# A change to a kernel

A Trainium2 kernel in raw Bass. Each change is traced through the code before it is run; then its result is given, and at the end why.

## The inputs

From the reference program:

~~~python
kernel_name = 'mk_conv_seq_d2_conv_nhwc256_r4_bc0e19'
~~~

The reference program's inputs, by name, type and shape:

~~~text
x: float32 [16, 56, 56, 64]
L0_conv_gamma: float32 [64]
L0_conv_beta: float32 [64]
L1_conv_n1_g: float32 [64]
L1_conv_n1_b: float32 [64]
L1_conv_n2_g: float32 [64]
L1_conv_n2_b: float32 [64]
L1_conv_w1: float32 [2, 8, 8, 8]
L1_conv_b1: float32 [2, 8, 8]
L1_conv_w2: float32 [2, 8, 8, 8]
L1_conv_b2: float32 [2, 8, 8]
L1_conv_mw1: float32 [64, 256]
L1_conv_mb1: float32 [256]
L1_conv_mw2: float32 [256, 64]
L1_conv_mb2: float32 [64]
~~~

## The kernel

This version passes the check below. Parts that the changes do not touch are left out, as marked.

~~~python
from contextlib import ExitStack
import numpy as np
import concourse.bass as bass
from concourse import mybir
F32 = mybir.dt.float32
F32R = mybir.dt.float32r
I32 = mybir.dt.int32
ALU = mybir.AluOpType
ACT = mybir.ActivationFunctionType
AX_X = mybir.AxisListType.X
B, H, W, C = 16, 56, 56, 64
N_TOK = B * H * W
NB = 8
BS = C // NB
HID = 4 * C
KF = H // 2 + 1
PAIRS = B // 2
ROWS = 2 * H
FREE = W * C
WP = W // 2
CH = C // 2
KR = 2 * KF
KHP = (KF + 1) // 2
SPEC = KF * KF
EPS_COV, EPS_LN, LAM = 1e-3, 1e-5, 0.01
# ... lines 26 to 31 left out
BANK_X, BANK_M, BANK_HID = 0, 3, 4
# ... lines 33 to 42 left out
    B_READERS[L1 + _k] = ("dve",)
def b_done(who, k):
# ... lines 45 to 50 stand in the diff
    for k, b in enumerate(banks):
        out.append((last[b], k <= last[b] and b not in banks[:k]))
# ... lines 53 to 59 stand in the diff
for _s in range(SLICES):
    C_ORDER += [("hid", _s, m, v) for m in range(2) for v in range(2)]
# ... lines 62 to 70 left out
C_BANK = [BANK_HID + 2 * what[2] + what[3] if what[0] == "hid" else BANK_M for what in C_ORDER]
C_BEFORE = before_in_bank(C_BANK)
C_ACT_DONE = {what: n + 1 for n, what in enumerate(what for what in C_ORDER if what[0] != "out")}
# ... lines 74 to 81 stand in the diff
    at, out = 0, {}
    for name, n in cols.items():
# ... lines 84 to 86 left out
def build(nc, x, consts, params, out):
    c_at, c_n = offsets(CONST_COLS)
    p_at, p_n = offsets(PARAM_COLS)
    x_v = x.rearrange("(t b) h w c -> t (b h) (w c)", b=2)
    out_v = out.rearrange("(t b) h w c -> t (b h) (w c)", b=2)
    with ExitStack() as ctx:
        def sb(name, shape, dtype=F32):
            return ctx.enter_context(nc.sbuf_tensor(name, shape, dtype))
        def sem(name):
            return ctx.enter_context(nc.semaphore(name))
        cst = sb("cst", [128, c_n])
        prm = sb("prm", [128, p_n])
        def cc(name, rows=128):
            return cst[0:rows, c_at[name][0]:c_at[name][1]]
        def pp(name, rows=128):
            return prm[0:rows, p_at[name][0]:p_at[name][1]]
        ident = cc("ident")
        wy = sb("wy", [128, 128])
        w1s = sb("w1s", [128, 512])
        w2s = sb("w2s", [128, 256])
        mw1s = sb("mw1s", [128, HID])
        hbias = sb("hbias", [128, 2])
        b1_dc = sb("b1_dc", [128, 2])
        negm = sb("negm", [128, 1])
        CW = 130
        xin = sb("xin", [ROWS, FREE])
        ybuf = sb("ybuf", [ROWS, FREE])
# ... lines 114 to 117 left out
        xT = sb("xT", [128, WP * ROWS])
# ... lines 119 to 124 left out
        oslice = sb("oslice", [ROWS, 2, SW * C])
        layer2 = sb("layer2", [128, L2_BUFS, 512])
        clamped = sb("clamped", [128, L2_BUFS, 512])
# ... lines 128 to 150 stand in the diff
        mult = sb("mult", [C, 2])
# ... lines 152 to 169 stand in the diff
        norm1_step = sem("norm1_step")
        r_begun, h0_scaled, p_first, h_scaled = sem("r_begun"), sem("h0_scaled"), sem("p_first"), sem("h_scaled")
        shrunk, y_ready = sem("shrunk"), sem("y_ready")
        h_ready, r_ready = sem("h_ready"), sem("r_ready")
        n2_ready = sem("n2_ready")
        stored = [sem("stored0"), sem("stored1")]
        bank = [psum[:, j, :] for j in range(8)]
# ... lines 177 to 185 left out
        h_tok = h_nat.rearrange("p (j w h) -> p w j h", j=CH, h=2)
        def quarter(q, cols):
            return slice(q * WP // 4 * cols, (q + 1) * WP // 4 * cols)
        def bc(ap2, n):
            return ap2.unsqueeze(2).broadcast_to((ROWS, n, C))
        def row(name, n):
            return pp(name, ROWS).unsqueeze(1).broadcast_to((ROWS, n, C))
# ... lines 193 to 202 left out
        with nc.Block() as block:
            @block.sync
            def _(sp):
# ... lines 206 to 229 stand in the diff
                load(2)
                for i in range(1, PAIRS - 2):
                    sp.wait_ge(pe_a, (i + 1) * A_CHUNKS + 7)
# ... lines 233 to 238 left out
                sp.wait_ge(stored[0], 16 * 4 * PAIRS)
                sp.wait_ge(stored[1], 16 * 3 * PAIRS)
            @block.gpsimd
# ... lines 242 to 248 stand in the diff
                nc.gpsimd.memset(u_r[:], 0.0).then_inc(s_ones, 1)
                y4 = ybuf[:].rearrange("p (w j h) -> p w j h", j=CH, h=2)
                r4 = [t.rearrange("p (w j h) -> p w j h", j=CH, h=2) for t in rf]
                def scale_and_bias(i):
# ... lines 253 to 255 left out
                    pool.wait_ge(norm1_step, 4 * i + 4)
                    nc.gpsimd.tensor_tensor(h4, h4, g, ALU.mult).then_inc(h_scaled, 1)
                    pool.wait_ge(h_scaled, i)
                    nc.gpsimd.tensor_tensor(h4, h4, b, ALU.add).then_inc(h_ready, 1)
                def first_residual():
                    h4 = h_nat.rearrange("p (j w h) -> p j w h", j=CH, h=2)
                    y3, r3 = (t.rearrange("p (w c) -> p w c", c=C) for t in (ybuf[:], rf[0]))
                    pool.wait_ge(norm1_step, 4)
                    nc.gpsimd.tensor_tensor(r3, y3, row("b1", W), ALU.add).then_inc(r_begun, 1)
                    pool.wait_ge(pe_b, S2)
                    nc.gpsimd.tensor_tensor(h4, h4, pp("g1", ROWS).rearrange("p (j h) -> p j h", h=2).unsqueeze(2)
                                            .broadcast_to((ROWS, CH, W, 2)), ALU.mult).then_inc(h0_scaled, 1)
                    pool.wait_ge(r_begun, 1)
                    pool.wait_ge(h0_scaled, 1)
                    nc.gpsimd.tensor_tensor(r4[0], r4[0], h_tok, ALU.add).then_inc(r_ready, 1)
                def residual(i):
                    pool.wait_ge(h_ready, i)
                    for k in range(2):
# ... lines 274 to 276 left out
                        nc.gpsimd.tensor_tensor(r4[i % 2][:, ws], h_tok[:, ws], y4[:, ws], ALU.add).then_inc(r_ready, 1)
# ... lines 278 to 285 left out
                pool.wait_ge(s_prm, 16)
# ... lines 287 to 296 left out
            def _(dve):
# ... lines 298 to 303 left out
                def covariance_and_factor():
                    count = [0]
                    def link(ins, wait=True):
                        ins.then_inc(s_dve, 1)
                        count[0] += 1
                        if wait:
                            dve.wait_ge(s_dve, count[0])
                    dve.wait_ge(s_pilot, 1)
                    nc.vector.tensor_copy(pilot[:], pil).then_inc(s_pilot_sb, 1)
                    dve.wait_ge(s_pilot_sb, 1)
                    dve.wait_ge(s_ones, 3)
# ... lines 315 to 321 stand in the diff
                    def centre(t):
                        dve.wait_ge(s_x[t % 4], 16 * (t // 4) + (0 if t % 4 == 0 else 16))
                        if t >= 2:
                            dve.wait_ge(s_gram, t - 1)
                        centred(t, slice(0, WP * CW), slice(0, FREE)).then_inc(s_cent, 1)
                    for q in range(4):
# ... lines 328 to 373 stand in the diff
                            link(nc.vector.scalar_tensor_tensor(
                                ahead_v[:, k % 2:k % 2 + 1], row_k[:, 1:2], inv, cc("minus", C)[:, k:k + 1],
                                ALU.mult, ALU.mult), wait=False)
                        link(nc.vector.scalar_tensor_tensor(
                            mult[:, k % 2:k % 2 + 1], now[:, k:k + 1], inv, cc("below", C)[:, k:k + 1],
                            ALU.mult, ALU.mult))
# ... lines 380 to 405 stand in the diff
                        last = nc.vector.bn_stats(stats[:, w, :], src[:, w * C:(w + 1) * C])
                    return last
                def mean_rstd(i, ln, half=None):
                    count = [1]
                    ws = slice(0, W) if half is None else slice(WP * half, WP * half + WP)
                    def link(ins):
                        ins.then_inc(ln_step[ln], 1)
                        count[0] += 1
                        return count[0]
# ... lines 415 to 418 left out
                    mean, dev, var, rstd, t = (small[:, 5 * ln + j, ws] for j in range(5))
# ... lines 420 to 435 left out
                    return t[:, k * WP * C:(k + 1) * WP * C].rearrange("p (w c) -> p w c", c=C)
                def multiply_rstd(i, k):
# ... lines 438 to 444 stand in the diff
                            last.then_inc(ln_step[0], 1)
                def ln1_subtract(i, k):
                    ws = slice(k * WP, (k + 1) * WP)
                    if i == 1 and k == 0:
                        dve.wait_ge(r_ready, 1)
                    nc.vector.tensor_tensor(h_tok[:, ws], ybuf[:].rearrange("p (w j h) -> p w j h", j=CH, h=2)[:, ws],
                                            small[:, 0, ws].unsqueeze(2).unsqueeze(2).broadcast_to((ROWS, WP, CH, 2)),
                                            ALU.subtract).then_inc(norm1_step, 1)
                def ln1_rstd(i, k):
                    dve.wait_ge(norm1_step, norm_count(i, 2 * k + 1))
                    nc.vector.tensor_tensor(half_h(k), half_h(k),
                                            small[:, 3, k * WP:(k + 1) * WP].unsqueeze(1).unsqueeze(3).broadcast_to((ROWS, CH, WP, 2)),
                                            ALU.mult).then_inc(norm1_step, 1)
                def ln2(i):
                    mean_rstd(i, 1)
                    if i < PAIRS - 2:
                        ev_whiten(i + 2, [0])
                    for k in range(2):
                        multiply_rstd(i, k)
# ... lines 464 to 477 stand in the diff
                        for dst, src, bias in layer_1_parts(k):
                            last = nc.vector.tensor_scalar(dst, src, bias, 0.0, ALU.add, ALU.max)
                        last.then_inc(b_dve, 1)
                def ev_layer_2(i, cs):
                    for c in cs:
# ... lines 483 to 487 left out
                        nc.vector.tensor_tensor(
# ... lines 489 to 491 left out
                            ALU.add).then_inc(b_dve, 1)
# ... lines 493 to 506 left out
                def ev_inv_h(i, ks):
                    for k in ks:
# ... lines 509 to 513 left out
                        nc.vector.tensor_tensor(r, bank[B_BANK[FIN + k]][0:ROWS, 0:7 * C].rearrange("p (j w) -> p w j", w=WP),
                                                r, ALU.add).then_inc(b_dve, 1)
# ... lines 516 to 520 left out
                def step(i, ahead, behind):
# ... lines 522 to 531 left out
                    if behind:
# ... lines 533 to 536 left out
                            ln2_stats(i - 1, k)
# ... lines 538 to 543 stand in the diff
                           lambda: ev_layer_2(i, [2]), lambda: (ev_layer_2(i, [3]), next_(ln1_stats, [2])))
# ... lines 545 to 557 left out
                def last_mlp(i):
# ... lines 559 to 568 left out
                    for s in range(1, SLICES):
# ... lines 570 to 583 stand in the diff
                for i in range(1, PAIRS - 1):
                    step(i, True, True)
                step(PAIRS - 1, False, True)
                last_mlp(PAIRS - 1)
            @block.tensor
            def _(pe):
                def covariance():
# ... lines 591 to 624 stand in the diff
                        rows = elim[:, j % 2, k:k + C + 1]
                        pe.wait_ge(s_dve, DV_COV + 4 * j)
                        one = nc.tensor.matmul(rowk_ps[k % 2], ident[0:C, k:k + 1].broadcast_to((C, C)), rows,
                                               start=True, stop=(k == 0))
                        if k > 0:
                            pe.wait_ge(s_dve, DV_COV + 4 * j + 2)
# ... lines 631 to 638 stand in the diff
                    j, earlier = B_BEFORE[k]
# ... lines 640 to 650 left out
                def free_c(i, k):
# ... lines 652 to 659 left out
                        pe.wait_ge(c_act, i * C_ACT + C_ACT_DONE[C_ORDER[j]])
# ... lines 661 to 691 stand in the diff
                        pe.wait_ge(norm1_step, 4)
# ... lines 693 to 704 left out
                def dft_w(i):
                    pe.wait_ge(b_act, i * B_ACT + b_done("act", S2 - 1))
                    for k in range(8):
                        t = free_b(i, S2 + k)
                        for j in range(min(4, KF - 4 * k)):
                            last = nc.tensor.matmul(t[:, j * 4 * KF:(j + 1) * 4 * KF], u_r[0:ROWS, (4 * k + j) * 128:(4 * k + j + 1) * 128],
# ... lines 711 to 716 stand in the diff
                        a, z = L1_PARTS[part]
# ... lines 718 to 725 left out
                                    one.then_inc(pe_b, 1)
# ... lines 727 to 733 stand in the diff
                        for r in range(2):
                            last = nc.tensor.matmul(t[C * r:C * r + C, j * C:j * C + C], o_g[:, at:at + C],
                                                    w2s[:, 128 * half + C * r:128 * half + C * r + C],
# ... lines 737 to 743 left out
                            last = nc.tensor.matmul(t[:, j * 112:j * 112 + 112], y_v[:, 4 * k + j, :], cc("invw"),
                                                    start=True, stop=True)
# ... lines 746 to 754 left out
                            one = nc.tensor.matmul(t[d][0:ROWS, 0:7 * C], cc("invh")[rows, ROWS * m:ROWS * m + ROWS], g[rows],
                                                   start=(m == 0), stop=(m == 1))
# ... lines 757 to 803 left out
                def step(i, ahead, ahead2, behind):
# ... lines 805 to 822 left out
                    dft_w(i)
# ... lines 824 to 829 stand in the diff
                    pe.wait_ge(b_dve, i * B_DVE + b_done("dve", L2 - 1))
# ... lines 831 to 853 left out
                    if behind:
# ... lines 855 to 860 stand in the diff
                transpose_x(1, range(7))
                step(0, True, True, False)
                for i in range(1, PAIRS - 2):
# ... lines 864 to 872 left out
                turn_out(PAIRS - 1, SLICES - 1)
            @block.scalar
            def _(act):
# ... lines 876 to 882 stand in the diff
                        if i > 1 and k == 2:
# ... lines 884 to 888 left out
                def scaled_dft_w(k, n):
                    t = bank[B_BANK[S2 + k]][:, 0:n * 4 * KF].rearrange("p (k s h w) -> p s h k w", s=2, h=2, w=KF)
                    for h in range(2):
                        last = nc.scalar.activation(p_v[:, :, h, 4 * k:4 * k + n, :], t[:, :, h], ACT.Identity,
                                                    scale=pp("g1c")[:, h:h + 1])
                        if k == 0:
                            last.then_inc(p_first, 1)
                    if k == 0:
                        act.wait_ge(p_first, 2)
                        for h in range(2):
                            last = nc.scalar.activation(p_v[:, 0, h, 0, 0:1], t[:, 0, h, 0, 0:1], ACT.Identity,
                                                        bias=b1_dc[:, h:h + 1], scale=pp("g1c")[:, h:h + 1])
                    last.then_inc(b_act, 1)
                def ev_dft_w(i):
                    for k in range(8):
# ... lines 904 to 909 left out
                        nc.scalar.copy(p_v[:, :, :, 4 * k:4 * k + n, :].rearrange("p s h k w -> p (s h) k w"), t).then_inc(b_act, 1)
# ... lines 911 to 926 left out
                def gelu(i, s, m):
                    for v in range(2):
                        k = C_AT["hid", s, m, v]
                        act.wait_ge(pe_c, i * C_CHUNKS + k + 1)
                        nc.scalar.activation(hid[:, s % 2, m, v, :], bank[C_BANK[k]][:, 0:4 * ROWS], ACT.Gelu,
                                             bias=hbias[:, m:m + 1]).then_inc(c_act, 1)
                def ev_mlp_t(i, s):
                    k = C_AT["mlp", s]
                    act.wait_ge(pe_c, i * C_CHUNKS + k + 1)
                    nc.scalar.activation(mlp_t[:], bank[C_BANK[k]][:, 0:4 * ROWS], ACT.Identity,
                                         bias=pp("mb2")).then_inc(c_act, 1)
# ... lines 938 to 948 left out
                def step(i, ahead2, behind):
# ... lines 950 to 969 left out
                    slice_(3, first_inv_w)
# ... lines 971 to 983 stand in the diff
                step(PAIRS - 1, False, True)
                ev_mlp_t(PAIRS - 2, SLICES - 1)
                ev_n2(PAIRS - 1, 0)
                for s in range(SLICES):
                    mlp(PAIRS - 1, s, lambda j: None)
# ... lines 989 to 995 stand in the diff
    c = np.zeros((128, n), np.float32)
# ... lines 997 to 1001 left out
    f1 = np.zeros((2, H, KF, 2, 2))
# ... lines 1003 to 1006 left out
    f2 = np.zeros((W, 2, 2, 2, KF))
# ... lines 1008 to 1045 left out
def layout(i):
# ... lines 1047 to 1054 left out
    G = CH // BS
    w1 = i["L1_conv_w1"].reshape(2, 2, G, BS, BS)
    w2 = i["L1_conv_w2"].reshape(2, 2, G, BS, BS)
# ... lines 1058 to 1070 left out
    put("mw1", np.tile(mix(i["L1_conv_mw1"]), (2, 1)))
# ... lines 1072 to 1082 left out
    b1c = np.zeros((2, 2, CH, 2), np.float32)
# ... lines 1084 to 1086 left out
    put("g2", np.tile(mix(i["L1_conv_n2_g"]), 2).reshape(128, 1))
# ... lines 1088 to 1104 left out
~~~

## The check

Each version is built for the chip and then run in the instruction-level simulator with its race detector on. The run must end, and the outputs must be finite and agree with the reference within bounds. A version can fail by a data race, a semaphore race, a deadlock, NaN or inf, wrong values, a read of memory that it has not written, or a refusal by the build. The simulator fills memory that was never written with NaN and refuses most reads of bytes that still belong to an earlier tile.

## Change 1, to the kernel above

~~~diff
--- before.py
+++ after.py
@@ -45,6 +45,10 @@
     return sum(who in readers for readers in B_READERS[:k + 1])
 B_ACT, B_DVE = (b_done(who, B_CHUNKS - 1) for who in ("act", "dve"))
 X_BESIDE = {1: [[0], [], [1], []], 2: [[2], [], [3], []], 3: [[4], [5], [6], []]}
+def x_bank(i, k):
+    if i == 0:
+        return 5 + k % 2
+    return BANK_M if i == 1 and k % 2 == 1 else BANK_X
 def before_in_bank(banks):
     last = {b: k for k, b in enumerate(banks)}
     out = []
@@ -53,7 +57,10 @@
         last[b] = k
     return out
 B_BANK = [(1, 2, 4, 5, 6, 7)[k % 6] if k < L2 else 1 + k % 2 for k in range(B_CHUNKS)]
-FIRST_WHITEN = (0, 1, 2, 3, 0, 1, 2)
+FIRST_WHITEN = (0, 1, 2, 3, 4, 5, 6)
+Y0_DVE = 40
+WIDE = 4
+ORDER = (4, 0, 1, 2, 3, 5, 6, 7)
 WHITEN = (BANK_X,) * 5 + (1, 2)
 B_BEFORE = before_in_bank(B_BANK)
 C_ORDER = [("n2", 0)]
@@ -74,8 +81,8 @@
 C_ACT, C_DVE = len(C_ACT_DONE), SLICES
 def out_done(s):
     return s + 1
-CONST_COLS = {"f1": 2 * KR, "f2": 4 * KF, "invw": 112, "invh": 2 * ROWS, "mask1": 256, "mask2": 128,
-              "below": C, "minus": C, "ident": 128}
+CONST_COLS = {"ident": 128, "below": C, "minus": C, "f1": 2 * KR, "f2": 4 * KF, "invw": 112, "invh": 2 * ROWS,
+              "mask1": 256, "mask2": 128}
 PARAM_COLS = {"w1": 512, "w2": 256, "mw1": HID, "mw2": 2 * C, "beta": C, "g1": C, "b1": C, "mb2": 1,
               "fb2": 128, "gamma": 1, "g2": 1, "b2": 1, "fb1": 2, "mb1": 2, "g1c": 2, "b1c": 2}
 def offsets(cols):
@@ -128,23 +135,29 @@
         stats = sb("stats", [ROWS, W, 6])
         small = sb("small", [ROWS, 10, W])
         psum = ctx.enter_context(nc.psum_tensor("psum", [128, 8, 512], F32))
-        s_cst, s_prm, s_x = sem("s_cst"), sem("s_prm"), [sem(f"s_x{j}") for j in range(4)]
+        s_ident, s_cst, s_prm, s_x = sem("s_ident"), sem("s_cst"), sem("s_prm"), [sem(f"s_x{j}") for j in range(4)]
         s_ones, s_pilot, s_pilot_sb = sem("s_ones"), sem("s_pilot"), sem("s_pilot_sb")
         s_cent, s_gram = sem("s_cent"), sem("s_gram")
         s_first, s_cent_part = [sem(f"s_first{q}") for q in range(4)], sem("s_cent_part")
+        s_last = [sem(f"s_last{q}") for q in range(4)]
         s_dve, s_pe = sem("s_dve"), sem("s_pe")
-        gram = psum[:, 0, 0:CW]
-        pil = psum[:, 1, 0:C]
-        row_ps = psum[0:1, 2, 0:C]
-        outer_ps = psum[0:C, 3, 0:C]
-        mcol_ps = psum[:, 4, 0:1]
+        s_negm, s_mw1, s_b1, s_beta, x0_ready, s_mlp_ps, s_mlp, s_masked = (sem(n) for n in ("s_negm", "s_mw1", "s_b1", "s_beta", "x0_ready", "s_mlp_ps", "s_mlp", "s_masked"))
+        h0_shift, h0_sub = sem("h0_shift"), sem("h0_sub")
+        gram = psum[:, 7, 0:CW]
+        pil = psum[:, 6, 0:C]
+        row_ps = psum[0:1, 6, 64:64 + C]
+        outer_ps = psum[0:C, 7, 256:256 + C]
+        mcol_ps = psum[:, 7, 320:321]
         rowk_ps = [psum[0:C, 5 + j, 0:C + 1] for j in range(2)]
         wt_ps = psum[0:C, 7, 0:C]
-        hb_ps = psum[:, 4, 8:10]
-        mwm_ps = psum[:, 4, 128:128 + HID]
+        hb_ps = psum[:, BANK_M, 0:2]
+        mwm_ps = psum[:, BANK_M, 128:128 + HID]
         pilot = sb("pilot", [128, C])
         pilot_w = sb("pilot_w", [ROWS, 128])
-        gtmp = sb("gtmp", [C, C + 2])
+        gtmp = sb("gtmp", [C, C + 1])
+        eps_i = sb("eps_i", [C, C])
+        one_row = sb("one_row", [1, ROWS])
+        beta_row = sb("beta_row", [1, C])
         elim = sb("elim", [C, 2, 2 * C])
         ahead_v = sb("ahead_v", [C, 2])
         pivot_inv = sb("pivot_inv", [C, 2])
@@ -152,18 +165,19 @@
         rowd = sb("rowd", [1, 4 * C])
         scol = sb("scol", [C, 4])
         ediag = sb("ediag", [C, C])
-        DV_WEIGHTS = 8
-        DV_MEAN = DV_WEIGHTS + 11
-        DV_COV = DV_MEAN + 1
-        DV_DIAG = DV_COV + 4 * (C - 1) - 1 + 3
+        DV_IDENT = 3
+        DV_GRAM = DV_IDENT + 3
+        DV_ROW = DV_GRAM + 1
+        DV_NEG = DV_ROW + 2
+        DV_COV = DV_NEG + 2
+        DV_ELIM = DV_COV + 4 * (C - 1) - 1
+        DV_DIAG = DV_ELIM + 3
         DV_W = DV_DIAG + 1 + 3 * 3 + 2
         DV_WY = DV_W + 2
-        DV_ALL = DV_WY + 2
-        PE_MEAN, PE_HB = 3, 5
         xbuf = [xin, ybuf, fbuf, n2]
         cent = [hbuf, rbuf]
         x_in, pe_a, pe_b, pe_c = sem("x_in"), sem("pe_a"), sem("pe_b"), sem("pe_c")
-        a_act, a_dve = sem("a_act"), sem("a_dve")
+        a_act, whitened = sem("a_act"), sem("whitened")
         b_act, b_dve = sem("b_act"), sem("b_dve")
         c_act, c_dve = sem("c_act"), sem("c_dve")
         ln_step = [sem("ln1_step"), sem("ln2_step")]
@@ -206,24 +220,28 @@
                 def load_for_covariance():
                     for q in range(4):
                         sp.dma_start(xin[:, quarter(q, 2 * C)], x_v[0][:, quarter(q, 2 * C)]).then_inc(s_first[q], 16)
-                    for t in range(1, PAIRS):
+                    sp.dma_start(beta_row[:], params[0:1, p_at["beta"][0]:p_at["beta"][1]]).then_inc(s_beta, 16)
+                    for t in range(1, PAIRS - 1):
                         if t >= 4:
                             sp.wait_ge(s_cent, t - 3)
                         sp.dma_start(xbuf[t % 4][:], x_v[t]).then_inc(s_x[t % 4], 16)
-                        if t == 2:
-                            sp.dma_start(cst[:], consts).then_inc(s_cst, 16)
                         if t == 3:
-                            sp.dma_start(prm[:], params).then_inc(s_prm, 16)
+                            sp.dma_start(cst[:, 0:c_at["f1"][0]], consts[:, 0:c_at["f1"][0]]).then_inc(s_ident, 16)
+                    sp.wait_ge(s_cent, PAIRS - 4)
+                    for q in range(4):
+                        cols = quarter(q, 2 * C)
+                        sp.dma_start(xbuf[3][:, cols], x_v[PAIRS - 1][:, cols]).then_inc(s_last[q], 16)
+                    sp.wait_ge(s_gram, PAIRS)
+                    sp.dma_start(prm[:], params).then_inc(s_prm, 16)
+                    sp.dma_start(cst[:, c_at["f1"][0]:c_n], consts[:, c_at["f1"][0]:c_n]).then_inc(s_cst, 16)
                 def load(p):
-                    src = x_v[p]
+                    src = x_v[ORDER[p]]
                     sp.dma_start(xin[:], src).then_inc(x_in, 16)
                 def store(p, s):
                     sp.wait_ge(c_dve, p * C_DVE + out_done(s))
-                    o = out_v[p]
+                    o = out_v[ORDER[p]]
                     sp.dma_start(o[:, s * SW * C:(s + 1) * SW * C], oslice[:, s % 2, :]).then_inc(stored[s % 2], 16)
                 load_for_covariance()
-                sp.wait_ge(s_cent, PAIRS - 3)
-                load(0)
                 sp.wait_ge(pe_a, 7)
                 load(1)
                 sp.wait_ge(pe_a, A_CHUNKS + 7)
@@ -242,7 +260,8 @@
             def _(pool):
                 nc.gpsimd.memset(pilot_w[:], 1.0 / ROWS).then_inc(s_ones, 1)
                 for t in cent:
-                    nc.gpsimd.memset(t[:].rearrange("p (w k) -> p w k", k=CW)[:, :, 2 * C:CW], 1.0).then_inc(s_ones, 1)
+                    nc.gpsimd.memset(t[:].rearrange("p (w k) -> p w k", k=CW)[:, :, 0:CW:CW - 1], 1.0).then_inc(s_ones, 1)
+                nc.gpsimd.memset(one_row[:], 1.0).then_inc(s_ones, 1)
                 nc.gpsimd.memset(wy[:], 0.0).then_inc(s_ones, 1)
                 nc.gpsimd.memset(o_g[:], 0.0).then_inc(s_ones, 1)
                 nc.gpsimd.memset(p_y[:], 0.0).then_inc(s_ones, 1)
@@ -315,7 +334,7 @@
                     def centred(t, cols_out, cols_in):
                         n = (cols_in.stop - cols_in.start) // (2 * C)
                         return nc.vector.tensor_tensor(
-                            cent[t % 2][:, cols_out].rearrange("p (w k) -> p w k", k=CW)[:, :, 0:2 * C].rearrange("p w (t c) -> p w t c", t=2),
+                            cent[t % 2][:, cols_out].rearrange("p (w k) -> p w k", k=CW)[:, :, 1:1 + 2 * C].rearrange("p w (t c) -> p w t c", t=2),
                             xbuf[t % 4][:, cols_in].rearrange("p (w t c) -> p w t c", t=2, c=C),
                             pilot[0:ROWS, :].unsqueeze(1).unsqueeze(1).broadcast_to((ROWS, n, 2, C)),
                             ALU.subtract)
@@ -328,46 +347,38 @@
                         if q > 0:
                             dve.wait_ge(s_first[q], 16)
                         centred(0, quarter(q, CW), quarter(q, 2 * C)).then_inc(s_cent_part if q < 3 else s_cent, 1)
-                    for t in range(1, PAIRS):
+                    for t in range(1, PAIRS - 1):
                         centre(t)
-                    dve.wait_ge(s_cst, 16)
-                    dve.wait_ge(s_prm, 16)
-                    for s in range(2):
-                        for h in range(2):
-                            cols = slice(256 * s + 128 * h, 256 * s + 128 * h + 128)
-                            link(nc.vector.tensor_tensor(w1s[:, cols], pp("w1")[:, cols],
-                                                         cc("mask1")[:, 128 * s:128 * s + 128], ALU.mult))
-                    for h in range(2):
-                        link(nc.vector.tensor_tensor(w2s[:, 128 * h:128 * h + 128],
-                                                     pp("w2")[:, 128 * h:128 * h + 128], cc("mask2"), ALU.mult))
-                    link(nc.vector.tensor_scalar(b1_dc[:], pp("b1c"), float(W), None, ALU.mult))
-                    link(nc.vector.tensor_scalar(mw1s[:], pp("mw1"), pp("g2"), None, ALU.mult))
-                    assert count[0] == DV_WEIGHTS
+                    dve.wait_ge(s_ident, 16)
+                    link(nc.vector.tensor_copy(elim[:, 0, C:2 * C], ident[0:C, 0:C]), wait=False)
+                    link(nc.vector.tensor_copy(elim[:, 1, C:2 * C], ident[0:C, 0:C]), wait=False)
+                    link(nc.vector.tensor_scalar(eps_i[:], ident[0:C, 0:C], EPS_COV, None, ALU.mult))
+                    assert count[0] == DV_IDENT
+                    dve.wait_ge(s_gram, PAIRS - 2)
+                    for q in range(4):
+                        dve.wait_ge(s_last[q], 16)
+                        centred(PAIRS - 1, quarter(q, CW), quarter(q, 2 * C)).then_inc(s_cent_part if q < 3 else s_cent, 1)
                     dve.wait_ge(s_gram, PAIRS)
-                    link(nc.vector.tensor_copy(gtmp[:], gram[C:2 * C, C:CW]))
-                    link(nc.vector.tensor_tensor(gtmp[:, 0:C], gram[0:C, 0:C], gtmp[:, 0:C], ALU.add))
-                    link(nc.vector.tensor_tensor(gtmp[:, C:C + 1], gram[0:C, 2 * C:2 * C + 1], gtmp[:, C:C + 1], ALU.add))
+                    link(nc.vector.tensor_copy(gtmp[:], gram[C:2 * C, C + 1:CW]))
+                    link(nc.vector.tensor_tensor(gtmp[:, C:C + 1], gram[0:C, 0:1], gtmp[:, C:C + 1], ALU.add), wait=False)
+                    link(nc.vector.tensor_tensor(gtmp[:, 0:C], gram[0:C, 1:C + 1], gtmp[:, 0:C], ALU.add))
+                    assert count[0] == DV_GRAM
                     dve.wait_ge(s_pe, 1)
                     link(nc.vector.tensor_scalar(rowd[:, 0:C], row_ps, 1.0 / N_TOK, None, ALU.mult))
+                    assert count[0] == DV_ROW
                     link(nc.vector.scalar_tensor_tensor(
                         rowd[:, 2 * C:3 * C], pilot[0:1, :], -1.0, rowd[:, 0:C], ALU.mult, ALU.subtract))
-                    link(nc.vector.tensor_copy(rowd[:, 3 * C:4 * C], rowd[:, 2 * C:3 * C]))
+                    link(nc.vector.tensor_copy(rowd[:, 3 * C:4 * C], rowd[:, 2 * C:3 * C]), wait=False)
+                    assert count[0] == DV_NEG
                     dve.wait_ge(s_pe, 2)
                     link(nc.vector.scalar_tensor_tensor(
                         gtmp[:, 0:C], outer_ps, -float(N_TOK), gtmp[:, 0:C], ALU.mult, ALU.add))
-                    link(nc.vector.tensor_scalar(
-                        gtmp[:, 0:C], gtmp[:, 0:C], 1.0 / (N_TOK - 1.0), 1.0 - EPS_COV, ALU.mult, ALU.mult))
-                    link(nc.vector.tensor_copy(elim[:, 0, C:2 * C], ident[0:C, 0:C]))
-                    link(nc.vector.tensor_copy(elim[:, 1, C:2 * C], ident[0:C, 0:C]))
-                    dve.wait_ge(s_pe, PE_MEAN)
-                    link(nc.vector.tensor_copy(negm[:], mcol_ps))
-                    assert count[0] == DV_MEAN
                     link(nc.vector.scalar_tensor_tensor(
-                        elim[:, 0, 0:C], ident[0:C, 0:C], EPS_COV, gtmp[:, 0:C], ALU.mult, ALU.add))
+                        elim[:, 0, 0:C], gtmp[:, 0:C], (1.0 - EPS_COV) / (N_TOK - 1.0), eps_i[:], ALU.mult, ALU.add))
                     assert count[0] == DV_COV
                     for k in range(C - 1):
                         now, row_k = elim[:, k % 2, :], rowk_ps[k % 2]
-                        dve.wait_ge(s_pe, PE_HB + k + 1)
+                        dve.wait_ge(s_pe, 2 + k + 1)
                         inv = pivot_inv[:, k % 2:k % 2 + 1]
                         link(nc.vector.reciprocal(inv, row_k[:, 0:1]))
                         if k < C - 2:
@@ -380,26 +391,38 @@
                         link(nc.vector.scalar_tensor_tensor(
                             elim[:, (k + 1) % 2, k + 1:k + 1 + C], row_k[:, 1:C + 1], mult[:, k % 2:k % 2 + 1],
                             now[:, k + 1:k + 1 + C], ALU.mult, ALU.add), wait=False)
-                    dve.wait_ge(s_dve, count[0])
+                    assert count[0] == DV_ELIM
+                    dve.wait_ge(s_dve, DV_ELIM)
                     for j in range(2):
                         link(nc.vector.tensor_tensor(ediag[:, j::2], elim[:, j, j:C:2], ident[0:C, j:C:2], ALU.mult))
                     link(nc.vector.reduce_sum(scol[:, 1:2], ediag[:], AX_X))
                     assert count[0] == DV_DIAG
                     rsqrt_newton(scol[:, 2:3], scol[:, 1:2], scol[:, 0:1], link)
+                    dve.wait_ge(s_prm, 16)
                     link(nc.vector.tensor_tensor(scol[:, 3:4], scol[:, 2:3], pp("gamma", C), ALU.mult))
                     link(nc.vector.tensor_scalar(ediag[:], elim[:, (C - 1) % 2, C:2 * C], scol[:, 3:4], None, ALU.mult))
                     assert count[0] == DV_W
-                    dve.wait_ge(s_pe, PE_HB + C - 1 + 1)
+                    dve.wait_ge(s_pe, 2 + C - 1 + 1)
                     dve.wait_ge(s_ones, MEMSETS)
                     for v in range(2):
                         link(nc.vector.tensor_copy(
                             wy[C * v:C * v + C, C * v:C * v + C].rearrange("p (j h) -> p h j", h=2),
                             wt_ps.rearrange("p (h j) -> p h j", h=2)))
                     assert count[0] == DV_WY
-                    dve.wait_ge(s_pe, PE_HB)
-                    link(nc.vector.tensor_tensor(hbias[:], hb_ps, pp("mb1"), ALU.add))
-                    link(nc.vector.scalar_tensor_tensor(mw1s[:], mwm_ps, -float(ROWS) / C, mw1s[:], ALU.mult, ALU.add))
-                    assert count[0] == DV_ALL
+                def folded_weights():
+                    dve.wait_ge(s_mlp_ps, 2)
+                    nc.vector.tensor_tensor(hbias[:], hb_ps, pp("mb1"), ALU.add).then_inc(s_mlp, 1)
+                    nc.vector.scalar_tensor_tensor(mw1s[:], mwm_ps, -float(ROWS) / C, mw1s[:], ALU.mult, ALU.add).then_inc(s_mlp, 1)
+                def masked_weights():
+                    dve.wait_ge(s_cst, 16)
+                    for s in range(2):
+                        for h in range(2):
+                            cols = slice(256 * s + 128 * h, 256 * s + 128 * h + 128)
+                            nc.vector.tensor_tensor(w1s[:, cols], pp("w1")[:, cols], cc("mask1")[:, 128 * s:128 * s + 128],
+                                                    ALU.mult).then_inc(s_masked, 1)
+                    for h in range(2):
+                        nc.vector.tensor_tensor(w2s[:, 128 * h:128 * h + 128], pp("w2")[:, 128 * h:128 * h + 128], cc("mask2"),
+                                                ALU.mult).then_inc(s_masked, 1)
                 LN_LINKS = (17, 15)
                 def stat_w(src, ws):
                     for w in ws:
@@ -438,7 +461,7 @@
                     nc.vector.tensor_tensor(half_w(n2, k), half_w(rf[i % 2], k), bc(small[:, 8, k * WP:(k + 1) * WP], WP),
                                             ALU.mult).then_inc(n2_ready, 1)
                 def ln1_stats(i, parts):
-                    dve.wait_ge(a_dve, (i + 1) * 7)
+                    dve.wait_ge(whitened, (i + 1) * 7)
                     for q in parts:
                         last = stat_w(ybuf, range(7 * q, 7 * q + 7))
                         if q == 7:
@@ -464,14 +487,14 @@
                 def ev_whiten(i, ks):
                     if i == 1:
                         dve.wait_ge(r_begun, 1)
-                    elif i > 1:
+                    else:
                         dve.wait_ge(r_ready, 2 * i - 1)
                     for k in ks:
                         dve.wait_ge(pe_a, i * A_CHUNKS + 7 + k + 1)
                         nc.vector.tensor_tensor(
                             ybuf[:, k * 512:(k + 1) * 512].rearrange("p (w c) -> p w c", c=C),
-                            bank[(WHITEN if i > 0 else FIRST_WHITEN)[k]][0:ROWS, :].rearrange("p (w c) -> p w c", c=C),
-                            row("beta", 8), ALU.add).then_inc(a_dve, 1)
+                            bank[WHITEN[k]][0:ROWS, :].rearrange("p (w c) -> p w c", c=C),
+                            row("beta", 8), ALU.add).then_inc(whitened, 1)
                 def ev_layer_1(i):
                     for k in L1_DVE:
                         dve.wait_ge(pe_b, i * B_CHUNKS + L1 + k + 1)
@@ -538,6 +561,8 @@
                         ln2(i - 1)
                     next_(ev_whiten, [1] if behind else [0, 1])
                     ev_layer_1(i)
+                    if i == 0:
+                        folded_weights()
                     slice_(0, lambda: next_(ev_whiten, [2, 3, 4]), lambda: next_(ev_whiten, [5]),
                            lambda: next_(ev_whiten, [6]), lambda: next_(ln1_stats, [0]))
                     slice_(1, lambda: ev_layer_2(i, [0]), lambda: (ev_layer_2(i, [1]), next_(ln1_stats, [1])),
@@ -570,14 +595,19 @@
                         ev_mlp(i, s)
                 def first_h():
                     for k in range(7):
-                        ev_whiten(0, [k])
-                        dve.wait_ge(a_dve, k + 1)
+                        dve.wait_ge(whitened, k + 1)
                         last = stat_w(ybuf, range(8 * k, 8 * k + 8))
                     last.then_inc(ln_step[0], 1)
                     mean_rstd(0, 0)
-                    for k in range(2):
-                        ln1_subtract(0, k)
-                        ln1_rstd(0, k)
+                    late, early = slice(Y0_DVE, W), slice(0, Y0_DVE)
+                    nc.vector.scalar_tensor_tensor(small[:, 4, late], small[:, 0, late], -1.0, small[:, 3, late],
+                                                   ALU.mult, ALU.mult).then_inc(h0_shift, 1)
+                    y4 = ybuf[:].rearrange("p (w j h) -> p w j h", j=CH, h=2)
+                    mean, rstd = (small[:, j, early].unsqueeze(2).unsqueeze(2).broadcast_to((ROWS, Y0_DVE, CH, 2)) for j in (0, 3))
+                    nc.vector.tensor_tensor(h_tok[:, early], y4[:, early], mean, ALU.subtract).then_inc(h0_sub, 1)
+                    dve.wait_ge(h0_sub, 1)
+                    nc.vector.tensor_tensor(h_tok[:, early], h_tok[:, early], rstd, ALU.mult).then_inc(norm1_step, 2)
+                    masked_weights()
                 covariance_and_factor()
                 first_h()
                 step(0, True, False)
@@ -591,34 +621,52 @@
                     pe.wait_ge(s_ones, 1)
                     pe.wait_ge(s_first[0], 16)
                     nc.tensor.matmul(pil, pilot_w[:], xin[:, 0:C], start=True, stop=True).then_inc(s_pilot, 1)
-                    def gram_tile(j, count, first_tile):
+                    def gram_tile(t):
                         for w in range(WP):
-                            if first_tile and w % 7 == 0 and w < 21:
-                                pe.wait_ge(s_cent_part, w // 7 + 1)
-                            if w == (21 if first_tile else 0):
-                                pe.wait_ge(s_cent, count)
-                            last = nc.tensor.matmul(gram, cent[j][:, w * CW:w * CW + 2 * C], cent[j][:, w * CW:w * CW + CW],
-                                                    start=(first_tile and w == 0), stop=False, skip_group_check=True)
+                            if t in (0, PAIRS - 1) and w % 7 == 0 and w < 21:
+                                pe.wait_ge(s_cent_part, w // 7 + (1 if t == 0 else 4))
+                            if w == (21 if t in (0, PAIRS - 1) else 0):
+                                pe.wait_ge(s_cent, t + 1)
+                            pair = cent[t % 2][:, w * CW:w * CW + CW]
+                            if t < WIDE:
+                                last = nc.tensor.matmul(gram, pair[:, 1:1 + 2 * C], pair, start=(t == 0 and w == 0), stop=False,
+                                                        skip_group_check=True)
+                                continue
+                            for v in range(2):
+                                cols = slice(v * (C + 1), (v + 1) * (C + 1))
+                                last = nc.tensor.matmul(gram[C * v:C * v + C, cols], pair[:, 1 + C * v:1 + C * v + C], pair[:, cols],
+                                                        start=False, stop=False, skip_group_check=True)
                         last.then_inc(s_gram, 1)
-                    gram_tile(0, 1, True)
-                    gram_tile(1, 2, False)
-                    for i in range(1, PAIRS // 2):
-                        for j in range(2):
-                            gram_tile(j, 2 * i + 1 + j, False)
-                    pe.wait_ge(s_cst, 16)
-                    pe.wait_ge(s_dve, DV_WEIGHTS + 3)
+                    for t in range(PAIRS):
+                        gram_tile(t)
+                        if t == 0:
+                            pe.wait_ge(s_beta, 16)
+                            pe.wait_ge(s_ones, MEMSETS)
+                            for k in range(5):
+                                beta_rows(k)
+                        if 4 <= t < PAIRS - 1:
+                            transpose_x(0, ((0, 1, 2), (3, 4), (5, 6))[t - 4])
+                    pe.wait_ge(s_ident, 16)
+                    pe.wait_ge(a_act, 7)
+                    pe.wait_ge(s_dve, DV_GRAM - 1)
                     nc.tensor.matmul(row_ps, gtmp[:, C:C + 1], ident[0:C, 0:C], start=True, stop=True).then_inc(s_pe, 1)
-                    pe.wait_ge(s_dve, DV_WEIGHTS + 4)
+                    pe.wait_ge(s_dve, DV_ROW)
                     nc.tensor.matmul(outer_ps, rowd[:, 0:C], rowd[:, 0:C], start=True, stop=True).then_inc(s_pe, 1)
-                    pe.wait_ge(s_dve, DV_WEIGHTS + 6)
-                    nc.tensor.matmul(mcol_ps, rowd[:, 2 * C:4 * C], ident[0:1, 0:1], start=True, stop=True).then_inc(s_pe, 1)
-                    pe.wait_ge(s_prm, 16)
-                    pe.wait_ge(s_dve, DV_MEAN)
+                def mean_column():
+                    pe.wait_ge(s_dve, DV_COV)
+                    nc.tensor.matmul(mcol_ps, rowd[:, 2 * C:4 * C], ident[0:1, 0:1], start=True, stop=True).then_inc(s_negm, 1)
+                def beta_rows(k):
+                    nc.tensor.matmul(bank[FIRST_WHITEN[k]][0:ROWS, :], one_row[:],
+                                     beta_row[:].unsqueeze(1).broadcast_to((1, 8, C)), start=True, stop=False,
+                                     skip_group_check=True)
+                def folded_weights():
+                    pe.wait_ge(s_mw1, 1)
+                    pe.wait_ge(a_act, 2 * 7)
                     for m in range(2):
                         last = nc.tensor.matmul(hb_ps[:, m:m + 1], pp("mw1", C)[:, HH * m:HH * m + HH], pp("b2", C),
                                                 start=True, stop=True)
-                    last.then_inc(s_pe, 1)
-                    nc.tensor.matmul(mwm_ps, pilot_w[0:C, :], mw1s[0:C, :], start=True, stop=True).then_inc(s_pe, 1)
+                    last.then_inc(s_mlp_ps, 1)
+                    nc.tensor.matmul(mwm_ps, pilot_w[0:C, :], mw1s[0:C, :], start=True, stop=True).then_inc(s_mlp_ps, 1)
                 def factor():
                     for k in range(C - 1):
                         j = max(k - 1, 0)
@@ -631,8 +679,12 @@
                             one = nc.tensor.matmul(rowk_ps[k % 2], ahead_v[:, j % 2:j % 2 + 1].broadcast_to((C, C)),
                                                    rows, start=False, stop=True)
                         one.then_inc(s_pe, 1)
-                        if k % 2 == 0 and 8 <= k < 8 + 2 * 7:
-                            transpose_x(0, [(k - 8) // 2])
+                        if k == 0:
+                            mean_column()
+                    pe.wait_ge(s_dve, DV_ELIM)
+                    for k in (5, 6):
+                        beta_rows(k)
+                    pe.wait_ge(s_negm, 2)
                     pe.wait_ge(s_dve, DV_W)
                     nc.tensor.transpose(wt_ps, ediag[:], ident[0:C, 0:C]).then_inc(s_pe, 1)
                 def free_b(i, k):
@@ -661,31 +713,35 @@
                     return bank[C_BANK[k]]
                 def transpose_x(i, ks):
                     if 0 in ks:
-                        pe.wait_ge(x_in, 16 * i + 16)
+                        pe.wait_ge(*((x_in, 16 * i) if i > 0 else (s_x[0], 16)))
                     for k in ks:
-                        if k > 0:
+                        if i == 0:
+                            if k == 1:
+                                pe.wait_ge(s_pilot_sb, 1)
+                            if k > 1:
+                                pe.wait_ge(a_act, k - 1)
+                        elif i == 1:
+                            pe.wait_ge(*((whitened, 1 + 3 * k) if k < 2 else (a_act, 7 + k - 1)))
+                        elif k > 0:
                             pe.wait_ge(a_act, i * 7 + k)
-                        elif i > 0:
-                            pe.wait_ge(a_dve, (i - 1) * 7 + 5)
-                        t = bank[BANK_X]
+                        elif i > 1:
+                            pe.wait_ge(whitened, (i - 1) * 7 + 5)
+                        t = bank[x_bank(i, k)]
                         for j in range(4):
                             w = 4 * k + j
                             last = nc.tensor.transpose(t[:, j * ROWS:(j + 1) * ROWS], xin[:, w * 128:w * 128 + 128],
                                                        ident[0:ROWS, 0:ROWS])
                         last.then_inc(pe_a, 1)
                 def whiten(i, ks):
-                    pe.wait_ge(a_act, i * 7 + 7)
+                    pe.wait_ge(*((a_act, i * 7 + 7) if i > 0 else (x0_ready, 1)))
                     for k in ks:
-                        if i == 0:
-                            if k >= 4:
-                                pe.wait_ge(a_dve, k - 3)
-                        elif 0 < k < 5:
-                            pe.wait_ge(a_dve, i * 7 + k)
+                        if i > 0 and 0 < k < 5:
+                            pe.wait_ge(whitened, i * 7 + k)
                         t = bank[(WHITEN if i > 0 else FIRST_WHITEN)[k]]
                         for j in range(4):
                             w = 4 * k + j
                             last = nc.tensor.matmul(t[0:ROWS, j * 128:(j + 1) * 128], xT[:, w * ROWS:(w + 1) * ROWS],
-                                                    wy[:], start=True, stop=True)
+                                                    wy[:], start=(i > 0), stop=True, skip_group_check=(i == 0))
                         last.then_inc(pe_a, 1)
                 def dft_h(i):
                     if i == 0:
@@ -711,6 +767,8 @@
                                                     cc("f2", ROWS), start=True, stop=True)
                         last.then_inc(pe_b, 1)
                 def layer_1(i):
+                    if i == 0:
+                        pe.wait_ge(s_masked, 6)
                     for k in range(0, 8, 2):
                         part, half = k // 4, k // 2 % 2
                         pe.wait_ge(b_act, i * B_ACT + b_done("act", S2 + 3 if part == 0 else L1 - 1))
@@ -727,7 +785,7 @@
                 def layer_2(i, c):
                     half, k = c // 4, c % 4
                     if c < 2 and i < PAIRS - 1:
-                        pe.wait_ge(a_dve, (i + 1) * 7 + 6 + c)
+                        pe.wait_ge(whitened, (i + 1) * 7 + 6 + c)
                     t = free_b(i, L2 + c)
                     for j in range(L2_KH[k]):
                         at = (half * KF + 8 * k + j) * KR
@@ -824,6 +882,8 @@
                     if ahead:
                         whiten(i + 1, [1])
                     layer_1(i)
+                    if i == 0:
+                        folded_weights()
                     if ahead:
                         whiten(i + 1, [2])
                     pe.wait_ge(b_act, i * B_ACT + b_done("act", L2 - 1))
@@ -855,6 +915,8 @@
                         turn_out(i - 1, 5)
                 covariance()
                 factor()
+                pe.wait_ge(s_cst, 16)
+                pe.wait_ge(s_prm, 16)
                 pe.wait_ge(s_dve, DV_WY)
                 pe.wait_ge(s_ones, MEMSETS)
                 whiten(0, range(7))
@@ -876,7 +938,7 @@
                 def ev_x(i, ks):
                     for k in ks:
                         act.wait_ge(pe_a, i * A_CHUNKS + k + 1)
-                        nc.scalar.activation(xT[:, k * 4 * ROWS:(k + 1) * 4 * ROWS], bank[BANK_X][:, 0:4 * ROWS],
+                        nc.scalar.activation(xT[:, k * 4 * ROWS:(k + 1) * 4 * ROWS], bank[x_bank(i, k)][:, 0:4 * ROWS],
                                              ACT.Identity, bias=negm[:]).then_inc(a_act, 1)
                 def ev_dft_h(i):
                     for k in range(8):
@@ -971,13 +1033,31 @@
                     slice_(4, lambda j: ev_inv_w(i, [4 + j]))
                     slice_(5, lambda j: None)
                     slice_(6, lambda j: None)
-                act.wait_ge(s_dve, DV_MEAN)
+                for k in range(7):
+                    act.wait_ge(pe_a, k + 1)
+                    nc.scalar.copy(xT[:, k * 4 * ROWS:(k + 1) * 4 * ROWS], bank[x_bank(0, k)][:, 0:4 * ROWS]).then_inc(a_act, 1)
+                act.wait_ge(s_negm, 1)
+                nc.scalar.copy(negm[:], mcol_ps).then_inc(s_negm, 1)
+                act.wait_ge(s_negm, 2)
+                act.wait_ge(a_act, 7)
+                nc.scalar.activation(xT[:], xT[:], ACT.Identity, bias=negm[:]).then_inc(x0_ready, 1)
+                act.wait_ge(s_prm, 16)
+                nc.scalar.activation(mw1s[:], pp("mw1"), ACT.Identity, scale=pp("g2")).then_inc(s_mw1, 1)
+                nc.scalar.activation(b1_dc[:], pp("b1c"), ACT.Identity, scale=float(W)).then_inc(s_b1, 1)
                 act.wait_ge(s_ones, MEMSETS)
-                act.wait_ge(s_prm, 16)
-                ev_x(0, range(7))
+                act.wait_ge(s_b1, 1)
+                for k in range(7):
+                    act.wait_ge(pe_a, 7 + k + 1)
+                    nc.scalar.copy(ybuf[:, k * 512:(k + 1) * 512], bank[FIRST_WHITEN[k]][0:ROWS, :]).then_inc(whitened, 1)
                 ev_x(1, range(7))
+                act.wait_ge(h0_shift, 1)
+                act.wait_ge(whitened, 7)
+                for w in range(Y0_DVE, W):
+                    last = nc.scalar.activation(h_tok[:, w], ybuf[:, w * C:(w + 1) * C].rearrange("p (j h) -> p j h", h=2),
+                                                ACT.Identity, bias=small[:, 4, w:w + 1], scale=small[:, 3, w:w + 1])
+                last.then_inc(norm1_step, 2)
                 step(0, True, False)
-                act.wait_ge(s_dve, DV_ALL)
+                act.wait_ge(s_mlp, 2)
                 for i in range(1, PAIRS - 2):
                     step(i, True, True)
                 step(PAIRS - 2, False, True)
@@ -989,7 +1069,7 @@
                 ev_mlp_t(PAIRS - 1, SLICES - 1)
 L2_KH = [8, 8, 8, KF - 24]
 L2_BUFS = 2
-MEMSETS = 7
+MEMSETS = 8
 L1_PARTS = [(0, 15), (15, KF)]
 def constants():
     at, n = offsets(CONST_COLS)
~~~

### Trace

1. The diff, hunk by hunk.
- `x_bank`: pair 0 in banks 5/6, pair 1 in banks 0/3. `FIRST_WHITEN` = banks 0..6; `Y0_DVE`, `WIDE`, `ORDER`.
- `CONST_COLS` puts `ident`, `below`, `minus` first.
- Semaphores `s_ident`, `s_last`, `s_negm`, `s_mlp_ps` and others are new. `gram`, `outer_ps`, `mcol_ps` go to bank 7, `pil`, `row_ps` to 6, `hb_ps`, `mwm_ps` to 3. `eps_i`, `one_row`, `beta_row` are new.
- DV_ constants are recounted; `whitened` replaces `a_dve`.
- SP splits the constant load, loads pair 7 by quarters, and follows `ORDER`.
- Pool sets ones columns 0 and 129, plus `one_row`.
- DVE: centring shifts by one column, the covariance chain is reordered, and weights move to two later functions.
- DVE `ev_whiten`, `first_h`: pair 0 evacuation goes to ACT, and the first h is split at w=40.
- PE: `gram_tile(t)`, `beta_rows`, and `transpose_x(0)` inside the covariance loop; `mean_column`; `folded_weights`; whiten 0 accumulates.
- ACT: copies to `xT`, `negm`, bias pass, `mw1s`, `b1_dc`, `ybuf`, late h. `MEMSETS` is 8.

2. Gram layout. A pair is [1, a(64), b(64), 1]. For t<4, `pair[:, 1:129]` against all 130 columns gives the full bank 7 region. For t>=4, v=0 writes rows 0:64, columns 0:65; v=1 writes rows 64:128, columns 65:130, from `pair[:, 65:129]`. DVE copies `gram[C:2*C, C + 1:CW]`, 65 columns (bb and the sum of b), then adds `gram[0:C, 0:1]` and `gram[0:C, 1:C + 1]`. `gtmp` has 65 columns. The bits set by the wide tiles cover the narrow ones. Values agree.

3. Tile recycling. Centre t waits `s_gram` t-1, so the Gram of t-2 is finished; tile 7 waits 6. Loads t=4,5,6 wait `s_cent` 1,2,3, and tile 7 into `n2` waits 4, meaning tile 3 has been centred. `s_x[0]` counts only t=4, hence 16 in both `centre(4)` and `transpose_x(0)`. `xin` then holds pair 4, which is `ORDER[0]`. PE's part counts: 1..3 for tile 0, 4..6 for tile 7; DVE produces three each time. Closed.

4. Memset count: `pilot_w` 1, cent 2 and 3, `one_row` 4, `wy` 5, `o_g` 6, `p_y` 7, `u_r` 8. Eight matches. DVE's wait for 3 still covers both cent tiles.

5. Does bank 6 conflict between `pil` and pair 0's transposes? k=1 waits `s_pilot_sb` 1. k=2 waits `a_act` 1 (bank 5 copied), k=3 waits 2, k=6 waits 5. `row_ps` in bank 6 comes after `a_act` 7. Closed.

6. Who writes the identity before those transposes? SP issues at t==3: `sp.dma_start(cst[:, 0:c_at["f1"][0]], ...).then_inc(s_ident, 16)`, then at t=4 waits `s_cent` 1 and issues `xin` on `s_x[0]`. On PE the loop runs `gram_tile(4)`, then, as `4 <= t`, `transpose_x(0, (0,1,2))`, whose operand is `ident[0:ROWS, 0:ROWS]`, that is `cst`. PE's waits up to there are `s_ones`, `s_first[0]`, `s_cent_part`, `s_cent` up to 5, `s_beta`, `s_x[0]` 16, `s_pilot_sb` and `a_act` 1. None is `s_ident`. `pe.wait_ge(s_ident, 16)` stands only after the whole `for t in range(PAIRS)` loop.

7. Could another engine carry the order? DVE's `dve.wait_ge(s_ident, 16)` comes after `centre(6)`. The first `s_cent` or part increment behind it belongs to tile 7, which PE waits for in `gram_tile(7)`. The transposes at t=4 (0,1,2), t=5 (3,4) and t=6 (5,6) all precede that. ACT waits on `pe_a` only. So through `s_ident` neither DVE nor ACT orders them.

8. Could the queue carry it? The `xin` load is issued later on the same SP queue, and its semaphore is awaited. The Trainium skill's DMA page says completion is not FIFO per issuing engine: a later DMA's semaphore reaching 16 says nothing about an earlier DMA's other engines, and the completion semaphore is the ordering an author has. Both copies have 112 or 128 partitions on 16 engines. The strongly ordered increments may make the bytes land in practice, since each lands after every earlier write of its SDMA engine, but the partition split differs between 112 and 128 rows only within those engines. By timing, the identity is likely present; by recorded order, no `s_ident` wait covers the read.

9. Elimination counts. DV_IDENT 3, DV_GRAM 6, DV_ROW 7, DV_NEG 9, DV_COV 11. Links: three; copy, column, block; row; negate, copy; outer, elim. All match. `row_ps` waits 5, when the summed column is finished. `outer_ps` (bank 7) waits 7, after the Gram reads. `mean_column` waits 11, after the outer read; `wt_ps` in bank 7 waits `s_negm` 2, after ACT's copy. Closed.

10. Beta accumulation. `beta_rows(0..4)` opens banks 0..4, untouched until `whiten(0)`. Banks 5, 6 are opened after `DV_ELIM`, when the rowk reads are over. K=1 operands both start at partition 0. `whiten` with start False adds on set bits. Closed.

11. After whitening: ACT's copies give `whitened` 1..7. `transpose_x(1)` k=0 waits 1 (bank 0), k=1 waits 4 (bank 3), k=2 waits `a_act` 8. `norm1_step` gets 2 from DVE and 2 from ACT; the consumers wait for 4, which needs both. `folded_weights` in bank 3 waits `a_act` 14; DVE reads it after `s_mlp_ps` 2, and ACT waits `s_mlp` 2 before pair 1. `load(1)` waits `pe_a` 7, and SP already waited `s_gram` 8, so DVE's reads of `xin` are over. No cycle appears: SP's parameter load needs `s_gram` 8, which needs only loads already issued.

12. Weighing. Arithmetic, counts, banks and progress close. What remains is step 6: PE reads `cst` for seven transposes while the DMA that writes it is awaited by nobody on that path. A detector following semaphores should report this at the first transpose. The doubt is whether same-queue issue plus `s_x[0]` is accepted as order. The forecast is a data race on the identity.

Verdict before the run: it fails with a data race (chance of passing: 23 in 100).

### Result

The version passed the check. It also gave the right result on a Trainium2 chip.

## Why change 1 passed

A near version failed with a data race:

~~~text
PsumBankConflict: PSUM bank conflict (core 0): PE WRITE(psum) and the earlier Activation READ(psum) both use PSUM bank 7, partitions 0-31, and nothing orders them: the earlier instruction is Activation instruction #8 and engine PE is only synchronized with Activation instructions through #7.
Prior Instruction I-8633 : ACT TensorCopy wait:S[s_negm]>=1 out=[dt.float32@negm_set:[[1, 128], [1, 1]]] in=[dt.float32@psum_set+3904:[[4096, 128], [1, 1]]]  update:S[s_negm]++1
[cut]
~~~

From that version to this one:

~~~diff
--- before.py
+++ after.py
@@ -685,4 +685,5 @@
                     for k in (5, 6):
                         beta_rows(k)
+                    pe.wait_ge(s_negm, 2)
                     pe.wait_ge(s_dve, DV_W)
                     nc.tensor.transpose(wt_ps, ediag[:], ident[0:C, 0:C]).then_inc(s_pe, 1)
~~~

The easiest break is bank 7. ACT reads the mean column there with `nc.scalar.copy(negm[:], mcol_ps).then_inc(s_negm, 1)`, and PE later writes `wt_ps` there. `pe.wait_ge(s_dve, DV_W)` covers DVE only, and PE's last wait on ACT before it is `pe.wait_ge(a_act, 7)`.

In `factor`, `pe.wait_ge(s_negm, 2)` closes this: PE's own matmul gives the first increment, ACT's copy the second. The near version lacks only that line. Its message names this copy (wait `s_negm`>=1, psum offset 3904 = 7*512+320) and says PE is synchronized with ACT through #7 while the copy is #8. The later writer is likely the `wt_ps` transpose; the cut message does not print it. The rule is the message's, and the Trainium skill's PSUM page has it too: guard by bank and quadrant, not address.

The early identity read also holds. SP issues the `s_ident` copy before pair 4's `xin` copy. Slowest dims 128 and 112 both give k = 16, so both use all 16 engines. The skill's DMA page says each semaphore increment lands only after every earlier write of its engine, so `s_x[0]` at 16 implies the identity has landed.

The trace in hindsight. Step 8 went wrong, carrying steps 6 and 7 to a race. It cited "completion is not FIFO per issuing engine", but the page's example is a later k = 1 copy against an earlier k = 16 one. Here 112 = 16*7 and 128 = 16*8, both k = 16. Step 8 itself named the strongly ordered increment, then set it aside as something that "may" work "in practice" and assumed that only a wait on `s_ident` counts as order. The printed issue order in `load_for_covariance`, `pe.wait_ge(*((x_in, 16 * i) if i > 0 else (s_x[0], 16)))` and the engine-count rule show the order. Its remark that the partition split differs decides nothing, since all 16 engines must report. Step 12 repeats the error in "awaited by nobody on that path" and in its forecast of a race; its "seven transposes" are seven chunks of four transposes each.

The page's advice to wait on the first copy's own semaphore is the general one; this case rests on its narrower statement. Steps 6 and 7 are right that no `s_ident` wait precedes these transposes. Step 9 correctly closed bank 7 through `s_negm` 2. No real second fault was named.

To carry over. When a load's own semaphore is awaited too late, check whether a later copy on the same hardware queue is awaited and uses every engine the first one used, before calling a race. When results of different engines are packed into one PSUM bank, check that the next writer waits for each reader there.
